# A change to a kernel

A Trainium2 kernel in raw Bass. Each change is traced through the code before it is run; then its result is given, and at the end why.

## The inputs

From the reference program:

~~~python
kernel_name = 'mk_metaformer_d2_conv_nchw512_r4_e0ccdc'
~~~

The reference program's inputs, by name, type and shape:

~~~text
x: float32 [16, 128, 24, 24]
L0_conv_codebook: float32 [1024]
L0_conv_bias: float32 [128]
L0_ffn_Wg: float32 [128, 8]
L0_ffn_W1: float32 [8, 128, 512]
L0_ffn_W2: float32 [8, 512, 128]
L1_conv_bias: float32 [128]
L1_conv_up_filter: float32 [12]
L1_conv_down_filter: float32 [12]
L1_ffn_router_w: float32 [128, 8]
L1_ffn_w1: float32 [8, 128, 256]
L1_ffn_w2: float32 [8, 256, 128]
L1_ffn_w3: float32 [8, 128, 256]
~~~

## The kernel

This version passes the check below. Parts that the changes do not touch are left out, as marked.

~~~python
from contextlib import ExitStack, contextmanager
import numpy as np
import concourse.bass as bass
from concourse import mybir
F32 = mybir.dt.float32
F32R = mybir.dt.float32r
BF16 = mybir.dt.bfloat16
I32 = mybir.dt.int32
U32 = mybir.dt.uint32
ALU = mybir.AluOpType
ACT = mybir.ActivationFunctionType
AX = mybir.AxisListType
P = 128
IMAGES, SIDE = 16, 24
PIXELS = SIDE * SIDE
TOKENS = IMAGES * PIXELS
TILES = TOKENS // P
EXPERTS = 8
FF = 512
BLOCKS = 2 * TILES + EXPERTS
TABLE = BLOCKS + 8
REGION = TOKENS + P
SPARE = TABLE - 2 * TILES
# ... lines 24 to 35 stand in the diff
IG = 4
IMAGE_GROUPS = IMAGES // IG
GROUPS = IMAGE_GROUPS * QT
NC = IG * P
CHOICES = 2 * IG
ANSWERS = GROUPS * TPX * CHOICES
FIR = 12
UP = 58
PAIRS = UP // 2
PPX = 2 * UP
# ... lines 46 to 57 left out
def pixels(q):
    return (ROWS if q < QT - 1 else SIDE - ROWS * (QT - 1)) * SIDE
# ... lines 60 to 62 left out
def need(eng, sem, value, beat=None):
    if isinstance(value, int) and value <= 0:
        return
    eng.wait_ge(sem, value)
    if beat is not None:
        eng.sem_inc(beat, 1)
def last_user(n, ring, turn):
    return n - ring if n >= ring else max(m for m in range(turn) if m % ring == n) - turn
def groups(eng, step, between=None):
    for q in range(QT):
        step(0, q)
    if between is not None:
        between()
    with eng.Fori(1, IMAGE_GROUPS) as ig:
        for q in range(QT):
            step(ig, q)
def before(ig, q):
    if q:
        return ig, q - 1
    return None if isinstance(ig, int) and ig == 0 else (ig - 1, QT - 1)
class Chain:
    def __init__(self, eng, sem, base=0):
        self.eng, self.sem, self.base, self.n = eng, sem, base, 0
    def after(self, ins, beat=None):
# ... lines 87 to 268 stand in the diff
        self.x = sb("x", [P, GROUPS, IG, P])
        self.ident = sb("ident", [P, P])
        self.before = sb("before", [P, P], BF16)
        self.ones = sb("ones", [P, P], BF16)
        self.blank = sb("blank", [P, EXPERTS, PAY])
        self.iota8 = sb("iota8", [P, CHOICES, EXPERTS])
        self.region = sb("region", [P, IG * EXPERTS])
        self.block_no = sb("block_no", [1, TABLE])
        self.dest = sb("dest", [P, GROUPS, CHOICES], I32)
        self.wg = sb("wg", [P, 2, EXPERTS])
        self.table = sb("table", [1, 2, TABLE], I32)
        self.gh = sb("gh", [P, N_UP * PPX], F32R)
        self.gl = sb("gl", [P, N_UP * PPX], F32R)
        self.down = sb("down", [P, N_DOWN * TPX])
class ExpertWeights:
    def __init__(self, nc, ctx, layer):
        sb = lambda n, d=F32: ctx.enter_context(nc.sbuf_tensor(f"{n}_{layer}", [P, EXPERTS * FF], d))
        self.w1h, self.w1l, self.w2 = sb("w1h", F32R), sb("w1l", F32R), sb("w2")
        self.w1f = self.w1l[:].bitcast(F32)
def weights_load(wt, eng, io, layer, w_in):
    k2 = FF // P if layer == 0 else FF // P // 2
    eng.dma_start(wt.w1f, io[f"w1_{layer}"].rearrange("p e f -> p (e f)")).then_inc(w_in, 16)
    eng.dma_start(wt.w2[:].rearrange("p (e k) -> p e k", e=EXPERTS)[:, :, 0:k2 * P],
                  io[f"w2_{layer}"].rearrange("p e c d -> p e (c d)")).then_inc(w_in, 16)
class Norm:
    def __init__(self, nc, ctx, sem, name, eps):
        sb = lambda n, s: ctx.enter_context(nc.sbuf_tensor(f"{name}_{n}", s, F32))
        self.nc, self.eps = nc, eps
        self.stats, self.mv = sb("stats", [P, IG, 6]), sb("mv", [P, IG, 2])
        self.rstd = sb("rstd", [P, IG])
        self.chain, self.beat = sem(f"{name}_chain"), sem(f"{name}_beat")
        self.var_ready, self.std_ready, self.applied = (sem(f"{name}_{n}") for n in ("var", "std", "applied"))
def norm_measure(m, dve, ig, q, x):
    nc, px, g = m.nc, pixels(q), QT * ig + q
    ch = Chain(dve, m.chain, NORM_STEPS * g)
    for t in range(IG):
        ins = nc.vector.bn_stats(m.stats[0:px, t, :], x[:, t, :])
    ch.after(ins, m.beat)
    for t in range(IG):
        ins = nc.vector.bn_aggr(m.mv[0:px, t, :], m.stats[0:px, t, :])
    ch.after(ins)
    nc.vector.tensor_scalar(m.rstd[0:px], m.mv[0:px, :, 1], m.eps, None, ALU.add).then_inc(m.var_ready, 1)
def norm_root(m, act, ig, q):
    px = pixels(q)
    need(act, m.var_ready, QT * ig + q + 1)
    m.nc.scalar.activation(m.rstd[0:px], m.rstd[0:px], ACT.Sqrt).then_inc(m.std_ready, 1)
def norm_scale(m, dve, ig, q):
    nc, px, g = m.nc, pixels(q), QT * ig + q
    ch = Chain(dve, m.chain, NORM_STEPS * g + 2)
    need(dve, m.std_ready, g + 1)
    ch.after(nc.vector.reciprocal(m.rstd[0:px], m.rstd[0:px]))
def norm_apply(m, dve, ig, q, out, x):
    px = pixels(q)
    for t in range(IG):
        ins = m.nc.vector.tensor_scalar(out[:, t, :], x[:, t, :], m.mv[0:px, t, 0:1], m.rstd[0:px, t:t + 1],
                                           ALU.subtract, ALU.mult)
    ins.then_inc(m.applied, 1)
class Router:
    def __init__(self, nc, ctx, sem, r, layer, xs):
        sb = lambda n, s, d=F32: ctx.enter_context(nc.sbuf_tensor(f"r{layer}_{n}", s, d))
        ps = lambda n: ctx.enter_context(nc.psum_tensor(f"r{layer}_ps_{n}", [P, 512], F32))
        self.nc, self.r, self.layer, self.xs = nc, r, layer, xs
        self.norm = Norm(nc, ctx, sem, f"ln{layer}", 1e-5)
# ... lines 332 to 349 left out
            sem(f"route_{n}") for n in ("chain", "pool_beat", "xn", "turned", "xnt", "logits", "picked", "gap", "exp",
                             "rank", "slot", "counted", "tail", "tails", "cleared", "dve_beat"))
# ... lines 352 to 355 left out
    px = pixels(q)
# ... lines 357 to 365 left out
    px = pixels(q)
    need(act, ro.norm.applied, QT * ig + q + 1)
    ro.nc.scalar.activation(ro.xn[0:px, q, 1, :, 0:P], ro.xn[0:px, q, 0, :, 0:P], ACT.Copy).then_inc(ro.xn_ready, 1)
def route_turn(ro, pe, ig, q):
    px, g = pixels(q), QT * ig + q
    need(pe, ro.norm.applied, g + 1)
    need(pe, ro.xnt_ready, g)
    for t in range(IG):
        ins = ro.nc.tensor.transpose(ro.ps_t[:, t * P:t * P + px], ro.xn[0:px, q, 0, t, 0:P], ro.r.ident[0:px, 0:px])
    ins.then_inc(ro.turned, 1)
def route_copy_turned(ro, act, ig, q):
    px, g = pixels(q), QT * ig + q
# ... lines 378 to 381 left out
def route_logits(ro, pe, ig, q):
    px, g = pixels(q), QT * ig + q
    need(pe, ro.xnt_ready, g + 1)
    need(pe, ro.picked_ready, g)
    for t in range(IG):
        ins = ro.nc.tensor.matmul(ro.ps_l[0:px, t * EXPERTS:(t + 1) * EXPERTS], ro.xnt[:, t, 0:px],
                                    ro.r.wg[:, ro.layer, :], start=True, stop=True)
    ins.then_inc(ro.logits_ready, 1)
def route_pick(ro, dve, ig, q):
    nc, px, g = ro.nc, pixels(q), QT * ig + q
    ch = Chain(dve, ro.chain, (PICK_STEPS + PLACE_STEPS) * g)
    need(dve, ro.logits_ready, g + 1, ro.dve_beat)
    cols = lambda t: ro.ps_l[0:px, t * EXPERTS:(t + 1) * EXPERTS]
    for t in range(IG):
        ins = nc.vector.max(ro.top[0:px, t, :], cols(t))
    ch.after(ins, ro.dve_beat)
    for t in range(IG):
        ins = nc.vector.max_index(ro.top_at[0:px, t, :], ro.top[0:px, t, :], cols(t))
# ... lines 400 to 409 left out
    px, g = pixels(q), QT * ig + q
# ... lines 411 to 413 left out
    nc, px, g = ro.nc, pixels(q), QT * ig + q
# ... lines 415 to 422 left out
def route_place(ro, dve, ig, q):
    nc, px, g = ro.nc, pixels(q), QT * ig + q
    ch = Chain(dve, ro.chain, (PICK_STEPS + PLACE_STEPS) * g + PICK_STEPS)
# ... lines 426 to 438 left out
    dve.sem_inc(ro.slot_ready, 1)
def route_scatter(ro, pool, ig, q):
    px, g = pixels(q), QT * ig + q
# ... lines 442 to 448 left out
def route_count_all(ro, pe):
    pe.wait_ge(ro.chain, (PICK_STEPS + PLACE_STEPS) * GROUPS)
    ro.nc.tensor.matmul(ro.ps_rank[:, 0:EXPERTS], ro.r.ones[:], ro.earlier[:], start=True, stop=True
                          ).then_inc(ro.counted, 1)
def route_make_table(ro, dve):
    nc, r = ro.nc, ro.r
    ch = Chain(dve, ro.chain, (PICK_STEPS + PLACE_STEPS) * GROUPS)
    dve.wait_ge(ro.counted, 1)
    ch.after(nc.vector.tensor_copy(ro.count[:], ro.ps_rank[:, 0:EXPERTS]))
    nc.vector.tensor_tensor(ro.tail_i[:], ro.count[0:1], r.region[0:1, 0:EXPERTS], ALU.add).then_inc(ro.tail_ready, 1)
# ... lines 459 to 465 left out
    block_no = r.block_no[:].unsqueeze(2).to_broadcast([1, TABLE, EXPERTS])
# ... lines 467 to 477 left out
    while shift < 8:
        n -= shift
        ch.after(nc.vector.scalar_tensor_tensor(t_e[:, 0:n], t_e[:, shift:shift + n], float(EXPERTS ** shift), t_e[:, 0:n],
                                                ALU.mult, ALU.add))
        shift *= 2
    nc.vector.tensor_copy(r.table[:, 1, 0:n], t_e[:, 0:n])
def route_store_tails(ro, sp):
    sp.wait_ge(ro.tail_ready, 1)
    for e in range(EXPERTS):
        end = sp.value_load(ro.tail_i[0:1, e:e + 1], min_val=0, max_val=EXPERTS * REGION - P)
        sp.dma_start(ro.xs[bass.ds(end, P), :], ro.r.blank[:, e, :]).then_inc(ro.tails, 16)
    sp.wait_ge(ro.tails, 16 * EXPERTS)
# ... lines 490 to 533 stand in the diff
                if last:
                    route_exponent(ro, act, *last)
                route_copy_rows(ro, act, ig, q)
                route_copy_turned(ro, act, ig, q)
            groups(act, step)
            route_exponent(ro, act, *LAST)
            act.wait_ge(w_in, 32)
# ... lines 541 to 557 stand in the diff
                    route_ranks(ro, pe, *last)
                route_turn(ro, pe, ig, q)
                route_logits(ro, pe, ig, q)
            groups(pe, step)
            route_ranks(ro, pe, *LAST)
# ... lines 563 to 573 stand in the diff
                norm_scale(ro.norm, dve, ig, q)
                route_normalise(ro, dve, ig, q)
                if last:
                    route_place(ro, dve, *last)
            groups(dve, step)
            route_pick(ro, dve, *LAST)
            dve.wait_ge(factors_in, 64)
            nc.vector.scalar_tensor_tensor(fa[:], fa[:], 4.0, fb[:], ALU.mult, ALU.mult).then_inc(g_ready, 1)
# ... lines 582 to 584 left out
            dve.wait_ge(gh_ready, 1)
            nc.vector.tensor_tensor(r.gl[:], fa[:], r.gh[:].bitcast(F32), ALU.subtract)
            dve.wait_ge(w_split, 1)
            nc.vector.tensor_tensor(wt.w1l[:], wt.w1f, wt.w1h[:].bitcast(F32), ALU.subtract)
def expert_phase(nc, r, wt, layer, xs, ys):
    chunks = FF // P if layer == 0 else FF // P // 2
    HID = chunks * P
    with ExitStack() as ctx:
        sb = lambda n, s, d=F32: ctx.enter_context(nc.sbuf_tensor(f"e{layer}_{n}", s, d))
        sem = ctx.enter_context(stage_semaphores(nc, f"e{layer}_"))
        ps = lambda n: [ctx.enter_context(nc.psum_tensor(f"e{layer}_ps_{n}{i}", [P, 512], F32)) for i in range(2)]
        U, AHEAD = 8, 7
        xg = sb("xg", [P, U, PAY])
        dest, weight = sb("dest", [P, U], I32), sb("weight", [P, U])
        xh, xl = sb("xh", [P, 2, P], F32R), sb("xl", [P, 2, P], F32R)
# ... lines 600 to 602 left out
        x_in = [sem(f"x_in{s}") for s in range(U)]
        stored = [sem(f"stored{s}") for s in range(U)]
# ... lines 605 to 616 left out
        def _(sp):
            row = lambda b: sp.value_load(r.table[0:1, 0, bass.ds(b, 1)], min_val=0, max_val=EXPERTS * REGION + (SPARE - 1) * P)
            def load(b, slot, again):
                start = row(b)
                if again:
                    sp.wait_ge(x_split, b - U + 1)
                sp.dma_start(xg[:, slot, :], xs[bass.ds(start, P), :]).then_inc(x_in[slot], 16)
            for s in range(AHEAD):
                load(s, s, False)
            def step(it, s, first):
# ... lines 627 to 629 left out
            for s in range(U):
                sp.wait_ge(x_in[s], 16 * (STEPS + (1 if s < AHEAD else 0)))
        @block.gpsimd
        def _(pool):
            def step(it, s, first):
                pool.wait_ge(y_ready, U * it + s + 1)
                pool.sem_inc(pool_beat, 1)
                nc.gpsimd.indirect_dma_start(ys, bass.IndirectOffsetOnAxis(ap=dest[:, s:s + 1], axis=0),
                                             y[:, s, :], None).then_inc(stored[s], 16)
            steps(pool, step)
            for s in range(U):
                pool.wait_ge(stored[s], 16 * STEPS)
        @block.tensor
        def _(pe):
# ... lines 644 to 647 left out
            def turn_x(b, s, turn_no, early):
                pe.wait_ge(x_in[s % U], 16 * (turn_no + 1))
# ... lines 650 to 661 left out
            def turn_h(b, s, early):
# ... lines 663 to 665 left out
                for c in range(chunks):
                    ins = nc.tensor.transpose(ps_ht[s % 2][:, c * P:(c + 1) * P], h[:, s % 2, c * P:(c + 1) * P], r.ident[:])
                ins.then_inc(h_turned, 1)
            def second_product(b, s, w, early):
# ... lines 670 to 672 left out
                for c in range(chunks):
                    ins = nc.tensor.matmul(ps_y[s % 2][:, 0:P], ht[:, s % 2, c * P:(c + 1) * P],
# ... lines 675 to 685 left out
            def step(it, s, first):
# ... lines 687 to 732 left out
            def split(b, s, turn_no, early):
                dve.wait_ge(x_turned, b + 1)
                if not early:
                    dve.wait_ge(h_ready, b - 1)
                i, slot = s % 2, s % U
                if not isinstance(turn_no, int) or turn_no:
                    dve.wait_ge(stored[slot], 16 * turn_no)
                nc.vector.tensor_copy(dest[:, slot:slot + 1], xg[:, slot, DEST:DEST + 1].bitcast(I32))
                nc.vector.tensor_copy(weight[:, slot:slot + 1], xg[:, slot, WEIGHT:WEIGHT + 1])
                nc.vector.tensor_copy(xh[:, i, :], ps_x[i][:, 0:P]).then_inc(hi_done, 1)
                dve.wait_ge(hi_done, b + 1)
                nc.vector.tensor_tensor(xl[:, i, :], ps_x[i][:, 0:P], xh[:, i, :].bitcast(F32), ALU.subtract
                                        ).then_inc(x_split, 1)
# ... lines 746 to 775 left out
        self.half, self.added, self.beat = sem("half"), sem("added"), sem("add_beat")
def answers_load(an, sp, ig, q):
    px, s = pixels(q), q % an.ring
# ... lines 779 to 782 left out
    px, s, g = pixels(q), q % an.ring, QT * ig + q
# ... lines 784 to 789 left out
def conv1_phase(nc, io, r, wt, xs, ys):
    with ExitStack() as ctx:
        sb = lambda n, s, d=F32: ctx.enter_context(nc.sbuf_tensor(f"c1_{n}", s, d))
        sem = ctx.enter_context(stage_semaphores(nc, "c1_"))
        ro = Router(nc, ctx, sem, r, 1, xs)
        an = Answers(nc, ctx, sem, r, ys, 2)
        lnc = Norm(nc, ctx, sem, "lnc", 1e-6)
        R = 10
        xf = sb("xf", [P, 2, NC])
        xh, xl = sb("xh", [P, QT, NC], F32R), sb("xl", [P, QT, NC], F32R)
        a, c = sb("a", [P, 2, NC]), sb("c", [P, R, NC])
        ps_y = [ctx.enter_context(nc.psum_tensor(f"c1_py{i}", [P, 512], F32)) for i in range(2)]
        ps_z = [ctx.enter_context(nc.psum_tensor(f"c1_pz{i}", [P, 512], F32)) for i in range(3)]
# ... lines 803 to 812 left out
        after = lambda n: [s + n for s in DOWN]
# ... lines 814 to 821 left out
            def turn(it):
                for n in range(PAIRS):
                    step(it, n)
# ... lines 825 to 850 left out
            def turn(ig):
                for q in range(QT):
                    add(ig + (q + AHEAD) // QT, (q + AHEAD) % QT)
                    route_scatter(ro, pool, ig, q)
# ... lines 855 to 864 left out
        def _(pe):
# ... lines 866 to 869 left out
            def up(ig, p):
# ... lines 871 to 879 left out
                for j, (m, k, q) in enumerate(parts):
                    ins = three(ps_y[p % 2][0:PPX, :], up_w(m), k, xh[0:k, q, :], xl[0:k, q, :], j == 0, j == len(parts) - 1)
                ins.then_inc(y_raw, 1)
            def down(ig, p):
                need(pe, y_clip, PAIRS * ig + p + 1)
                t, rho = divmod(p, ROWS)
                for q, m in ((t - 1, ROWS + rho), (t, rho)):
# ... lines 887 to 891 left out
                    ins = nc.tensor.matmul(ps_z[q % 3][0:rows, :], r.down[0:PPX, m * TPX:m * TPX + rows], c[0:PPX, p % R, :],
                                           start=p == ROWS * q, stop=p == last_pair(q))
                ins.then_inc(down_done, 1)
            def step(it, n):
# ... lines 896 to 909 left out
        def _(act):
            act.wait_ge(bias_in, 32)
            for q in range(QT):
                ins = nc.scalar.activation(xh[:, q], xf[:, 0], ACT.Copy)
            ins.then_inc(bias_high, 1)
            def high_x(ig, q):
                px = pixels(q)
                need(act, lnc.applied, QT * ig + q + 1)
                need(act, y_raw, PAIRS * (ig - 1) + last_pair(q) + 1)
                nc.scalar.activation(xh[0:px, q], xf[0:px, q % 2], ACT.Copy).then_inc(xh_ready, 1)
# ... lines 920 to 923 left out
            def step(it, n):
# ... lines 925 to 942 left out
        def _(dve):
            dve.wait_ge(bias_high, 1)
            for q in range(QT):
                ins = nc.vector.tensor_tensor(xl[:, q], xf[:, 0], xh[:, q].bitcast(F32), ALU.subtract)
# ... lines 947 to 951 left out
            def normalise(ig, q):
                px = pixels(q)
                need(dve, xl_ready, QT * ig + last_user(q, 2, QT) + 1)
                if isinstance(ig, int) and ig == 0 and q < 2:
                    dve.wait_ge(bias_split, 1)
                x = r.x[0:px, bass.ds(QT * ig + q, 1)].rearrange("p a t c -> p (a t) c")
                norm_apply(lnc, dve, ig, q, xf[0:px, q % 2].rearrange("p (t c) -> p t c", c=P), x)
            def low_x(ig, q):
                px = pixels(q)
                need(dve, xh_ready, QT * ig + q + 1)
                nc.vector.tensor_tensor(xl[0:px, q], xf[0:px, q % 2], xh[0:px, q].bitcast(F32), ALU.subtract
                                        ).then_inc(xl_ready, 1)
            def leaky(ig, p):
# ... lines 965 to 967 left out
                nc.vector.scalar_tensor_tensor(c[0:PPX, p % R, :], a[0:PPX, p % 2, :], 0.2, a[0:PPX, p % 2, :],
                                               ALU.mult, ALU.max).then_inc(y_leaky, 1)
# ... lines 970 to 972 left out
            def sum_z(ig, q):
# ... lines 974 to 976 left out
                nc.vector.scalar_tensor_tensor(x, ps_z[q % 3][0:px, :], GAIN, x, ALU.mult, ALU.add).then_inc(z_added, 1)
                need(dve, z_added, g + 1, ro.norm.beat)
                norm_measure(ro.norm, dve, ig, q, r.x[0:px, bass.ds(g, 1)].rearrange("p a t c -> p (a t) c"))
            def step(it, n):
# ... lines 981 to 1000 left out
            dve.wait_ge(w_split, 1)
            nc.vector.tensor_tensor(wt.w1l[:], wt.w1f, wt.w1h[:].bitcast(F32), ALU.subtract)
def combine_phase(nc, r, ys, out):
    with ExitStack() as ctx:
        sem = ctx.enter_context(stage_semaphores(nc, "m_"))
        an = Answers(nc, ctx, sem, r, ys, QT)
        stored = sem("stored")
# ... lines 1008 to 1015 left out
        def _(act):
            def store(ig, q):
                need(act, an.added, QT * ig + q + 1)
                act.dma_start(tile_of(out, ig, q), r.x[0:pixels(q), bass.ds(QT * ig + q, 1)].rearrange("p a t c -> p (a t) c")
                              ).then_inc(stored, 16)
            groups(act, store)
            act.wait_ge(stored, 16 * GROUPS)
def host_layouts(a):
# ... lines 1024 to 1048 stand in the diff
    io["wg1"] = np.asarray(a["L1_ffn_router_w"])
    io["w1_0"] = np.asarray(a["L0_ffn_W1"]).transpose(1, 0, 2)
    io["w2_0"] = np.asarray(a["L0_ffn_W2"]).reshape(EXPERTS, 4, P, P).transpose(2, 0, 1, 3)
    io["w1_1"] = np.concatenate([np.asarray(a["L1_ffn_w1"]), np.asarray(a["L1_ffn_w3"])], 2).transpose(1, 0, 2)
    io["w2_1"] = np.asarray(a["L1_ffn_w2"]).reshape(EXPERTS, 2, P, P).transpose(2, 0, 1, 3)
    p = np.arange(P)
    io["ident"] = np.eye(P, dtype=f32)
    io["before"] = (p[:, None] < p[None, :]).astype(f32)
# ... lines 1057 to 1060 left out
    blank = np.zeros((EXPERTS + SPARE, P, PAY), np.int32)
# ... lines 1062 to 1080 left out
    pix = (np.arange(P) < PPX)[:, None]
    fa, fb = np.zeros((P, N_DOWN, TPX), f32), np.zeros((P, N_DOWN, TPX), f32)
    for m in range(N_DOWN):
        kr, kc = 2 * (m - h[None, :]) + e[:, None], j[:, None] - 2 * w[None, :]
        fa[:, m] = np.where(pix & (kr >= 0) & (kr < FIR), fd[np.clip(FIR - 1 - kr, 0, FIR - 1)], 0)
        fb[:, m] = np.where(pix & (kc >= 0) & (kc < FIR), fd[np.clip(FIR - 1 - kc, 0, FIR - 1)], 0)
    io["down_a"], io["down_b"] = fa, fb
    io["bias1"] = np.ascontiguousarray(np.broadcast_to(np.asarray(a["L1_conv_bias"]), (1, IG, P))).reshape(1, NC)
# ... lines 1089 to 1102 stand in the diff
            conv1_phase(nc, io, r, wt, xs, ys)
            expert_phase(nc, r, wt, 1, xs, ys)
        combine_phase(nc, r, ys, out)
def kernel(**inputs):
    import concourse.bacc as bacc
    from concourse.bass_utils import run_bass_kernel_spmd
    nc = bacc.Bacc("TRN2", target_bir_lowering=False, num_devices=1)
    arrays = {f"in_{k}": v for k, v in host_layouts(inputs).items()}
    io = {k[3:]: nc.dram_tensor(k, v.shape, mybir.dt.from_np(v.dtype), kind="ExternalInput").ap() for k, v in arrays.items()}
# ... lines 1112 to 1115 left out
~~~

## The check

Each version is built for the chip and then run in the instruction-level simulator with its race detector on. The run must end, and the outputs must be finite and agree with the reference within bounds. A version can fail by a data race, a semaphore race, a deadlock, NaN or inf, wrong values, a read of memory that it has not written, or a refusal by the build. The simulator fills memory that was never written with NaN and refuses most reads of bytes that still belong to an earlier tile. The race detector takes semaphore waits and drains, with what follows from them, as order. Queue order serves between TensorE's matmuls and transposes, except in the row-tile case below; on another engine it does not order a compute instruction's write after an earlier compute instruction's read, whatever the distance. It also counts as data races, when nothing orders them, two engines on one PSUM bank and 32-partition quadrant, reads included; two matmuls from different row tiles of one tiling mode into one bank and quadrant; and two Pool instructions in which different Q7 cores both read or both write the same 16 partitions, the cores being counted from each operand's start partition. A wait on an engine's compute instruction covers its earlier compute instructions. Most reads of SBUF or PSUM bytes last written under another tensor's name are refused, padding included.

## Change 1, to the kernel above

~~~diff
--- before.py
+++ after.py
@@ -24,12 +24,15 @@
 PAY = 132
 DEST, WEIGHT = P, P + 1
 NORM_STEPS, PICK_STEPS, PLACE_STEPS = 3, 6, 4
-CGS, CIN, RPAD = 4, 32, 32
+CGS, CIN = 5, 26
+CP = CGS * SIDE
+LAST_CIN = P - CIN * (CGS - 1)
+LAST_P = (CGS - 1) * SIDE
 TAPS, HALO = 7, 3
 WPAD = SIDE + 2 * HALO
-NW = IMAGES * SIDE
-KLEN = TAPS * P
-WRING = 4
+NW = SIDE * IMAGES
+KLEN = TAPS * CP
+WRING, NRING = 4, 3
 ROWS = 5
 TPX = ROWS * SIDE
 QT = 5
@@ -87,182 +90,199 @@
         ins.then_inc(self.sem, 1)
         self.n += 1
         need(self.eng, self.sem, self.base + self.n, beat)
-def conv0_phase(nc, io, x1d):
+def conv0_phase(nc, io, r, xs, x):
     with ExitStack() as ctx:
         sb = lambda n, s, d=F32: ctx.enter_context(nc.sbuf_tensor(n, s, d))
         sem = ctx.enter_context(stage_semaphores(nc, ""))
-        x = sb("c0_x", [P, NW, CIN])
-        pad = sb("c0_pad", [P, CIN, IMAGES, WPAD])
-        sq = sb("c0_sq", [P, NW, CIN])
-        part = sb("c0_part", [P, NW])
-        rstd = sb("c0_rstd", [P, NW])
+        cen = sb("c0_cen", [P, NW, CIN])
+        part, rstd = sb("c0_part", [P, NW]), sb("c0_rstd", [P, NW])
         wring = sb("c0_w", [P, WRING, KLEN])
         wh, wl = sb("c0_wh", [P, 2, KLEN], F32R), sb("c0_wl", [P, 2, KLEN], F32R)
-        ph, pl = sb("c0_ph", [P, 2, IMAGES, WPAD], F32R), sb("c0_pl", [P, 2, IMAGES, WPAD], F32R)
-        tmp = sb("c0_tmp", [P, 2, NW])
-        bias = sb("c0_bias", [P, CIN])
-        mean_w = sb("c0_meanw", [P, P])
-        check = sb("c0_check", [P, 2, NW])
-        osign = sb("c0_osign", [P, 2])
+        nrm = sb("c0_nrm", [P, NRING, IMAGE_GROUPS, WPAD, IG])
+        ph, pl = sb("c0_ph", [P, 2, IMAGE_GROUPS, WPAD, IG], F32R), sb("c0_pl", [P, 2, IMAGE_GROUPS, WPAD, IG], F32R)
+        bias, check, osign = sb("c0_bias", [P, CIN]), sb("c0_check", [P, NW]), sb("c0_osign", [P, 2])
+        mean_w, before_f = sb("c0_meanw", [P, CP]), sb("before_f", [P, P])
+        sq = r.x[:].rearrange("p g t c -> p (g t c)")[:, 0:NW * CIN].rearrange("p (n c) -> p n c", c=CIN)
         ps_stat = [ctx.enter_context(nc.psum_tensor(f"c0_ps{i}", [P, 512], F32)) for i in range(4)]
         ps = [ctx.enter_context(nc.psum_tensor(f"c0_acc{i}", [P, 512], F32)) for i in range(4)]
-        mean_w_in = sem("c0_mean_w_in")
-        consts_in, x_in = sem("c0_consts_in"), [sem(f"c0_x_in{i}") for i in range(4)]
+        mean_w_in, consts_in, route_consts, blank_in = sem("c0_mean_w_in"), sem("c0_consts_in"), sem("c0_route_consts"), sem("c0_blank_in")
+        x_in = [sem(f"c0_x_in{i}") for i in range(4)]
         w_in = [sem(f"c0_w_in{i}") for i in range(WRING)]
-        padded, sums, mean_ready, centred = sem("c0_padded"), sem("c0_sums"), sem("c0_mean"), sem("c0_centred")
-        var_summed, var_ready, std_ready = sem("c0_var_summed"), sem("c0_var_ready"), sem("c0_std_ready")
-        squared, chain, rstd_ready, normed = sem("c0_squared"), sem("c0_chain"), sem("c0_rstd_ready"), sem("c0_normed")
-        acc_ready, acc_free, x1_ready, stored = sem("c0_acc_ready"), sem("c0_acc_free"), sem("c0_x1_ready"), sem("c0_stored")
-        w_free, high_ready, split_ready, act_beat = (sem(n) for n in ("c0_w_free", "c0_high", "c0_split", "c0_act_beat"))
+        (cleared, ones_set, summed, mean_ready, centred, squared, var_summed, var_ready, var_eps, std_ready, inverted, rstd_ready,
+         before_ready) = (sem("c0_" + n) for n in ("cleared", "ones", "summed", "mean", "centred", "squared", "var_summed", "var",
+                                                   "var_eps", "std", "inverted", "rstd", "before"))
+        wh_ready, w_free, normed, ph_ready, split_ready, acc_ready, scaled, acc_free = (
+            sem("c0_" + n) for n in ("wh", "w_free", "normed", "ph", "split", "acc", "scaled", "acc_free"))
         Q = NW // 4
-        PER_STORE = 8
+        quarter = lambda q: slice(q * Q, (q + 1) * Q)
         block = ctx.enter_context(nc.Block())
-        def store(eng, cg):
-            eng.wait_ge(x1_ready, CIN)
-            for n in range(0, IMAGES, PER_STORE):
-                eng.dma_start(
-                    x1d[:, n * SIDE:(n + PER_STORE) * SIDE, cg * CIN:(cg + 1) * CIN],
-                    x[cg * RPAD:cg * RPAD + SIDE, n * SIDE:(n + PER_STORE) * SIDE, :]).then_inc(stored, 16)
-        def normalise(vector, n):
-            v = pad[:, :, n, HALO:HALO + SIDE]
-            return vector.tensor_tensor(v, v, rstd[:, n * SIDE:(n + 1) * SIDE].unsqueeze(1).to_broadcast([P, CIN, SIDE]), ALU.mult)
         @block.sync
         def _(sp):
             for q in range(4):
-                sp.dma_start(x[:, q * Q:(q + 1) * Q, :], io["xh"][:, q * Q:(q + 1) * Q, :]).then_inc(x_in[q], 16)
-            with sp.Fori(0, CIN // WRING) as it:
-                for s in range(WRING):
-                    sp.wait_ge(w_free, WRING * it + s + 1)
-                    sp.dma_start(wring[:, s, :], io["w0"][bass.ds(WRING * it + s, 1)].rearrange("a p k -> p (a k)")
-                                 ).then_inc(w_in[s], 16)
-            store(sp, 0)
-            store(sp, 1)
-            sp.wait_ge(stored, 16 * IMAGES // PER_STORE * CGS)
+                sp.dma_start(x[0:CP, quarter(q), :], io["xh"][:, quarter(q), :]).then_inc(x_in[q], 16)
+            for i in range(CIN):
+                if i >= WRING:
+                    sp.wait_ge(w_free, i - WRING + 1)
+                sp.dma_start(wring[0:CP, i % WRING, :], io["w0"][i]).then_inc(w_in[i % WRING], 16)
+            sp.wait_ge(route_consts, 16 * 9)
+            sp.wait_ge(blank_in, 16)
         @block.gpsimd
         def _(pool):
-            nc.gpsimd.memset(pad[:, :, :, 0:HALO], 0.0).then_inc(padded, 1)
-            nc.gpsimd.memset(pad[:, :, :, HALO + SIDE:], 0.0).then_inc(padded, 1)
-            for q in range(4):
-                pool.wait_ge(rstd_ready, q + 1)
-                normalise(nc.gpsimd, 4 * q + 3).then_inc(normed, 1)
+            nc.gpsimd.memset(sq[LAST_P:CP, :, LAST_CIN:CIN], 0.0).then_inc(cleared, 1)
+            pool.wait_ge(cleared, 1)
+            nc.gpsimd.memset(nrm[:, :, :, 0:HALO, :].rearrange("p s g w t -> p (s g) w t"), 0.0).then_inc(cleared, 1)
+            nc.gpsimd.memset(nrm[:, :, :, HALO + SIDE:, :].rearrange("p s g w t -> p (s g) w t"), 0.0).then_inc(cleared, 1)
+            nc.gpsimd.memset(r.ones[:], 1.0).then_inc(ones_set, 1)
+            pool.wait_ge(cleared, 3)
+            pool.wait_ge(ones_set, 1)
+            pool.wait_ge(rstd_ready, 1)
+            for i in range(CIN):
+                if i >= NRING:
+                    pool.wait_ge(split_ready, i - NRING + 1)
+                nc.gpsimd.tensor_tensor(nrm[0:CP, i % NRING, :, HALO:HALO + SIDE, :].rearrange("p g w t -> p g (w t)"),
+                                        cen[0:CP, :, i].rearrange("p (g n) -> p g n", g=IMAGE_GROUPS),
+                                        rstd[0:CP, :].rearrange("p (g n) -> p g n", g=IMAGE_GROUPS), ALU.mult).then_inc(normed, 1)
         @block.scalar
         def _(act):
-            act.dma_start(mean_w[:], io["mean_w"]).then_inc(mean_w_in, 16)
-            act.wait_ge(x_in[1], 16)
-            for dst, name in ((bias[:], "bias0"), (check[:], "check"), (osign[:], "osign")):
+            act.dma_start(mean_w[0:CP], io["mean_w"]).then_inc(mean_w_in, 16)
+            for dst, name in ((bias[0:CP], "bias0"), (check[0:CP], "check"), (osign[0:CP], "osign")):
                 act.dma_start(dst, io[name]).then_inc(consts_in, 16)
+            for dst, name in ((r.ident[:], "ident"), (before_f[:], "before"), (r.region[:], "region"),
+                              (r.wg[:, 0, :], "wg0"), (r.wg[:, 1, :], "wg1"), (r.block_no[:], "block_no"), (r.dest[:], "dest")):
+                act.dma_start(dst, io[name]).then_inc(route_consts, 16)
+            act.dma_start(r.iota8[:].rearrange("p a e -> p (a e)"), io["iota8"]).then_inc(route_consts, 16)
+            act.dma_start(r.blank[:].rearrange("p e c -> p (e c)"), io["blank"]).then_inc(route_consts, 16)
+            act.dma_start(xs[EXPERTS * REGION:, :], io["blank_rows"]).then_inc(blank_in, 16)
+            def square(q):
+                act.wait_ge(centred, q + 1)
+                nc.scalar.activation(sq[0:CP, quarter(q), 0:LAST_CIN], cen[0:CP, quarter(q), 0:LAST_CIN], ACT.Square)
+                nc.scalar.activation(sq[0:LAST_P, quarter(q), LAST_CIN:CIN], cen[0:LAST_P, quarter(q), LAST_CIN:CIN], ACT.Square
+                                     ).then_inc(squared, 1)
+            def high_w(i):
+                act.wait_ge(w_in[i % WRING], 16 * (i // WRING + 1))
+                if i >= 2:
+                    act.wait_ge(acc_ready, i - 1)
+                nc.scalar.activation(wh[0:CP, i % 2], wring[0:CP, i % WRING], ACT.Copy).then_inc(wh_ready, 1)
+            def high_x(i):
+                act.wait_ge(normed, i + 1)
+                nc.scalar.activation(ph[0:CP, i % 2], nrm[0:CP, i % NRING], ACT.Copy).then_inc(ph_ready, 1)
+            def scale_out(i):
+                act.wait_ge(acc_ready, i + 1)
+                acc = ps[i % 4][0:CP, 0:NW].rearrange("p (a b t) -> p a b t", b=2, t=IG)
+                for odd in range(2):
+                    ins = nc.scalar.activation(acc[:, :, odd, :], acc[:, :, odd, :], ACT.Identity, bias=bias[0:CP, i:i + 1],
+                                               scale=osign[0:CP, (i + odd) % 2:(i + odd) % 2 + 1])
+                ins.then_inc(scaled, 1)
             for q in range(4):
-                act.wait_ge(centred, q + 1)
-                src = pad[:, :, 4 * q:4 * q + 4, HALO:HALO + SIDE].rearrange("p c n w -> p n w c")
-                for k in range(4):
-                    ins = nc.scalar.activation(sq[:, q * Q + k * SIDE:q * Q + (k + 1) * SIDE, :], src[:, k], ACT.Square)
-                ins.then_inc(squared, 1)
-            for q in range(4):
-                act.wait_ge(var_ready, q + 1)
-                cols = slice(q * Q, (q + 1) * Q)
-                nc.scalar.activation(rstd[:, cols], rstd[:, cols], ACT.Sqrt).then_inc(std_ready, 1)
-            act.wait_ge(normed, 8)
-            act.wait_ge(padded, 2)
-            with act.Fori(0, CIN // WRING) as it:
-                for s in range(WRING):
-                    act.wait_ge(w_in[s], 16 * it + 16)
-                    act.sem_inc(act_beat, 1)
-                    act.wait_ge(acc_ready, WRING * it + s + 1)
-                    act.sem_inc(act_beat, 1)
-                    nc.scalar.activation(wh[:, s % 2], wring[:, s], ACT.Copy)
-                    nc.scalar.activation(ph[:, s % 2], pad[:, bass.ds(WRING * it + s, 1)].rearrange("p a n w -> p (a n) w"), ACT.Copy
-                                         ).then_inc(high_ready, 1)
-            store(act, 2)
-            store(act, 3)
+                square(q)
+            act.wait_ge(var_eps, 1)
+            nc.scalar.activation(rstd[0:CP], rstd[0:CP], ACT.Sqrt).then_inc(std_ready, 1)
+            for i in range(2):
+                high_w(i)
+            act.wait_ge(cleared, 3)
+            high_x(0)
+            act.wait_ge(consts_in, 48)
+            for i in range(CIN):
+                if i + 1 < CIN:
+                    if i + 1 >= 2:
+                        high_w(i + 1)
+                    high_x(i + 1)
+                if i:
+                    scale_out(i - 1)
+            scale_out(CIN - 1)
         @block.tensor
         def _(pe):
             pe.wait_ge(mean_w_in, 16)
             def mean(q):
-                pe.wait_ge(sums, q + 1)
-                nc.tensor.matmul(ps_stat[q][:, 0:Q], mean_w[:], part[:, q * Q:(q + 1) * Q], start=True, stop=True
+                pe.wait_ge(summed, q + 1)
+                nc.tensor.matmul(ps_stat[q][0:CP, 0:Q], mean_w[0:CP], part[0:CP, quarter(q)], start=True, stop=True
                                  ).then_inc(mean_ready, 1)
             def variance(q):
-                pe.wait_ge(squared, q + 1)
-                for c in range(CIN):
-                    ins = nc.tensor.matmul(ps_stat[q][:, 0:Q], mean_w[:], sq[:, q * Q:(q + 1) * Q, c], start=c == 0, stop=c == CIN - 1)
-                ins.then_inc(var_summed, 1)
-            mean(0)
-            mean(1)
+                pe.wait_ge(var_summed, q + 1)
+                nc.tensor.matmul(ps_stat[q][0:CP, Q:2 * Q], mean_w[0:CP], part[0:CP, quarter(q)], start=True, stop=True
+                                 ).then_inc(var_ready, 1)
             for q in range(4):
-                if q < 2:
-                    mean(q + 2)
-                variance(q)
-            pe.sem_inc(acc_ready, 2)
-            with pe.Fori(0, CIN // WRING) as it:
-                for s in range(WRING):
-                    pe.wait_ge(split_ready, WRING * it + s + 1)
-                    pe.wait_ge(acc_free, WRING * it + s + 1)
-                    h = s % 2
-                    parts = ((wl, ph), (wh, pl), (wh, ph))
-                    for n in range(3 * TAPS):
-                        kw, (w, v) = n // 3, parts[n % 3]
-                        ins = nc.tensor.matmul(ps[s][:, 0:NW], w[:, h, kw * P:(kw + 1) * P], v[:, h, :, kw:kw + SIDE],
-                                               start=n == 0, stop=n == 3 * TAPS - 1)
-                    ins.then_inc(acc_ready, 1)
+                mean(q)
+                if q >= 2:
+                    variance(q - 2)
+            variance(2)
+            variance(3)
+            for i in range(CIN):
+                h = i % 2
+                pe.wait_ge(split_ready, i + 1)
+                if i >= 4:
+                    pe.wait_ge(acc_free, i - 3)
+                parts = ((wh, ph), (wl, ph), (wh, pl))
+                for n in range(3 * TAPS):
+                    kw, (w, v) = n // 3, parts[n % 3]
+                    ins = nc.tensor.matmul(ps[i % 4][0:CP, 0:NW], w[0:CP, h, kw * CP:(kw + 1) * CP], v[0:CP, h, :, kw:kw + SIDE, :].rearrange("p g w t -> p g (w t)"),
+                                           start=n == 0, stop=n == 3 * TAPS - 1)
+                ins.then_inc(acc_ready, 1)
         @block.vector
         def _(dve):
-            dve.sem_inc(acc_free, WRING)
-            dve.sem_inc(w_free, WRING)
-            ch = Chain(dve, chain)
             def add_up(q):
-                cols = slice(q * Q, (q + 1) * Q)
                 dve.wait_ge(x_in[q], 16)
-                nc.vector.tensor_reduce(part[:, cols], x[:, cols, :], AX.X, ALU.add).then_inc(sums, 1)
+                nc.vector.tensor_reduce(part[0:CP, quarter(q)], x[0:CP, quarter(q), :], AX.X, ALU.add).then_inc(summed, 1)
             def centre(q):
                 dve.wait_ge(mean_ready, q + 1)
-                for k in range(4):
-                    c = slice(q * Q + k * SIDE, q * Q + (k + 1) * SIDE)
-                    ins = nc.vector.tensor_tensor(
-                        pad[:, :, 4 * q + k, HALO:HALO + SIDE].rearrange("p c w -> p w c"), x[:, c, :],
-                        ps_stat[q][:, k * SIDE:(k + 1) * SIDE].unsqueeze(2).to_broadcast([P, SIDE, CIN]), ALU.subtract)
-                ins.then_inc(centred, 1)
+                nc.vector.tensor_tensor(cen[0:CP, quarter(q), :], x[0:CP, quarter(q), :],
+                                        ps_stat[q][0:CP, 0:Q].unsqueeze(2).to_broadcast([CP, Q, CIN]), ALU.subtract
+                                        ).then_inc(centred, 1)
+            def sum_squares(q):
+                if q == 0:
+                    dve.wait_ge(cleared, 1)
+                dve.wait_ge(squared, q + 1)
+                nc.vector.tensor_reduce(part[0:CP, quarter(q)], sq[0:CP, quarter(q), :], AX.X, ALU.add).then_inc(var_summed, 1)
+            def add_eps(q):
+                dve.wait_ge(var_ready, q + 1)
+                return nc.vector.tensor_scalar(rstd[0:CP, quarter(q)], ps_stat[q][0:CP, Q:2 * Q], 1e-6, None, ALU.add)
+            def low_w(i):
+                dve.wait_ge(wh_ready, i + 1)
+                nc.vector.tensor_tensor(wl[0:CP, i % 2], wring[0:CP, i % WRING], wh[0:CP, i % 2].bitcast(F32), ALU.subtract
+                                        ).then_inc(w_free, 1)
+            def low_x(i):
+                dve.wait_ge(ph_ready, i + 1)
+                nc.vector.tensor_tensor(pl[0:CP, i % 2], nrm[0:CP, i % NRING], ph[0:CP, i % 2].bitcast(F32), ALU.subtract
+                                        ).then_inc(split_ready, 1)
+            def add_out(i):
+                dve.wait_ge(scaled, i + 1)
+                nc.vector.tensor_tensor(x[0:CP, :, i], ps[i % 4][0:CP, 0:NW], x[0:CP, :, i], ALU.add).then_inc(acc_free, 1)
             add_up(0)
-            for q in range(4):
-                if q < 3:
-                    add_up(q + 1)
-                centre(q)
+            add_up(1)
+            centre(0)
+            add_up(2)
+            centre(1)
+            sum_squares(0)
+            add_up(3)
+            centre(2)
+            sum_squares(1)
+            centre(3)
+            sum_squares(2)
+            add_eps(0)
+            add_eps(1)
+            sum_squares(3)
+            add_eps(2)
+            add_eps(3).then_inc(var_eps, 1)
+            dve.wait_ge(route_consts, 16 * 9)
+            nc.vector.tensor_copy(r.before[:], before_f[:]).then_inc(before_ready, 1)
             dve.wait_ge(consts_in, 48)
-            for q in range(4):
-                cols = slice(q * Q, (q + 1) * Q)
-                dve.wait_ge(var_summed, q + 1)
-                nc.vector.tensor_scalar(rstd[:, cols], ps_stat[q][:, 0:Q], 1e-6, None, ALU.add).then_inc(var_ready, 1)
-                dve.wait_ge(std_ready, q + 1)
-                ch.after(nc.vector.reciprocal(rstd[:, cols], rstd[:, cols]))
-                ch.after(nc.vector.tensor_tensor(rstd[:, cols], rstd[:, cols], check[:, 0, cols], ALU.mult))
-                dve.sem_inc(rstd_ready, 1)
-                for k in range(3):
-                    ins = normalise(nc.vector, 4 * q + k)
-                ins.then_inc(normed, 1)
-            dve.wait_ge(normed, 8)
-            def split(i, s):
-                h = s % 2
-                dve.wait_ge(high_ready, i + 1)
-                nc.vector.tensor_tensor(wl[:, h], wring[:, s % WRING], wh[:, h].bitcast(F32), ALU.subtract).then_inc(w_free, 1)
-                nc.vector.tensor_tensor(pl[:, h], pad[:, bass.ds(i, 1)].rearrange("p a n w -> p (a n) w"), ph[:, h].bitcast(F32),
-                                        ALU.subtract).then_inc(split_ready, 1)
-            base = ch.n
-            def turn(it, last):
-                step = Chain(dve, chain, base + 2 * WRING * it)
-                for s in range(WRING):
-                    i = WRING * it + s
-                    if not (last and s == WRING - 1):
-                        split(i + 1, s + 1)
-                    dve.wait_ge(acc_ready, i + 3)
-                    step.after(nc.vector.scalar_tensor_tensor(tmp[:, s % 2, :], ps[s][:, 0:NW], osign[:, s % 2:s % 2 + 1],
-                                                              check[:, 1, :], ALU.mult, ALU.mult))
-                    dve.sem_inc(acc_free, 1)
-                    xr = x[:, :, bass.ds(i, 1)].rearrange("p n a -> p (n a)")
-                    step.after(nc.vector.scalar_tensor_tensor(xr, tmp[:, s % 2, :], bias[:, bass.ds(i, 1)], xr, ALU.add, ALU.add))
-                    dve.sem_inc(x1_ready, 1)
-            split(0, 0)
-            with dve.Fori(0, CIN // WRING - 1) as it:
-                turn(it, False)
-            turn(CIN // WRING - 1, True)
+            dve.wait_ge(std_ready, 1)
+            nc.vector.reciprocal(rstd[0:CP], rstd[0:CP]).then_inc(inverted, 1)
+            dve.wait_ge(inverted, 1)
+            nc.vector.tensor_tensor(rstd[0:CP], rstd[0:CP], check[0:CP], ALU.mult).then_inc(rstd_ready, 1)
+            low_w(0)
+            low_w(1)
+            low_x(0)
+            for i in range(CIN):
+                if i + 1 < CIN:
+                    if i + 1 >= 2:
+                        low_w(i + 1)
+                    low_x(i + 1)
+                if i:
+                    add_out(i - 1)
+            add_out(CIN - 1)
+            dve.wait_ge(acc_free, CIN)
+            dve.wait_ge(before_ready, 1)
 class Routing:
     def __init__(self, nc, ctx):
         sb = lambda n, s, d=F32: ctx.enter_context(nc.sbuf_tensor(n, s, d))
@@ -490,44 +510,45 @@
 def route_finish(ro, pool):
     for q in range(QT):
         pool.wait_ge(ro.scattered[q], 16 * CHOICES * IMAGE_GROUPS)
-def route0_phase(nc, io, r, wt, xs, src):
+def route0_phase(nc, io, r, wt, xs, c0_x, x1d):
     with ExitStack() as ctx:
         sem = ctx.enter_context(stage_semaphores(nc, "r0_"))
         ro = Router(nc, ctx, sem, r, 0, xs)
         fa, fb = (ctx.enter_context(nc.sbuf_tensor(n, [P, N_UP * PPX], F32)) for n in ("factor_a", "factor_b"))
-        before_f = ctx.enter_context(nc.sbuf_tensor("before_f", [P, P], F32))
         down_b = ctx.enter_context(nc.sbuf_tensor("down_b", [P, N_DOWN * TPX], F32))
         x_in = [sem(f"x_in{q}") for q in range(QT)]
-        consts_in, blank_in, init, w_in, w_split, factors_in, g_ready, gh_ready, blank_out = (
-            sem(n) for n in ("consts_in", "blank_in", "init", "w_in", "w_split", "factors_in", "g", "gh", "blank_out"))
+        x_out = [sem(f"x_out{ig}") for ig in range(IMAGE_GROUPS)]
+        w_in, w_split, factors_in, g_ready, gh_ready = (sem(n) for n in ("w_in", "w_split", "factors_in", "g", "gh"))
         block = ctx.enter_context(nc.Block())
         LAST = (IMAGE_GROUPS - 1, QT - 1)
         @block.sync
         def _(sp):
+            for ig in range(IMAGE_GROUPS):
+                sp.dma_start(x1d[ig].rearrange("p w t c -> p (w t) c"), c0_x[0:CP, ig * SIDE * IG:(ig + 1) * SIDE * IG, :]
+                             ).then_inc(x_out[ig], 16)
             def load(ig, q):
-                px = pixels(q)
-                need(sp, ro.norm.applied, QT * (ig - 1) + q + 1)
-                for row in range(px // SIDE):
-                    sp.dma_start(r.x[row * SIDE:(row + 1) * SIDE, bass.ds(QT * ig + q, 1)].rearrange("p a t c -> p (a t) c"),
-                                 src[ROWS * q + row].rearrange("(n w) c -> w n c", w=SIDE)[:, bass.ds(IG * ig, IG), :]
-                                 ).then_inc(x_in[q], 16)
+                if q == 0:
+                    sp.wait_ge(x_out[ig], 16)
+                if ig:
+                    sp.wait_ge(ro.norm.applied, QT * (ig - 1) + q + 1)
+                for row in range(pixels(q) // SIDE):
+                    for cg in range(CGS):
+                        cw = CIN if cg < CGS - 1 else LAST_CIN
+                        sp.dma_start(r.x[row * SIDE:(row + 1) * SIDE, QT * ig + q, :, cg * CIN:cg * CIN + cw],
+                                     x1d[ig, cg * SIDE + ROWS * q + row, :, :, 0:cw]).then_inc(x_in[q], 16)
             def load_weights():
                 for dst, name in ((fa, "up_a"), (fb, "up_b"), (r.down, "down_a"), (down_b, "down_b")):
                     sp.dma_start(dst[:], io[name].rearrange("p m k -> p (m k)")).then_inc(factors_in, 16)
                 weights_load(wt, sp, io, 0, w_in)
-            groups(sp, load, load_weights)
-            sp.wait_ge(blank_in, 16)
+            for q in range(QT):
+                load(0, q)
+            load_weights()
+            for ig in range(1, IMAGE_GROUPS):
+                for q in range(QT):
+                    load(ig, q)
             route_store_tails(ro, sp)
         @block.scalar
         def _(act):
-            for dst, name in ((r.ident[:], "ident"), (before_f[:], "before"), (r.region[:], "region"),
-                              (r.wg[:, 0, :], "wg0"), (r.wg[:, 1, :], "wg1")):
-                act.dma_start(dst, io[name]).then_inc(consts_in, 16)
-            act.dma_start(r.iota8[:].rearrange("p a e -> p (a e)"), io["iota8"]).then_inc(consts_in, 16)
-            act.dma_start(r.block_no[:], io["block_no"]).then_inc(consts_in, 16)
-            act.dma_start(r.dest[:], io["dest"]).then_inc(consts_in, 16)
-            act.dma_start(r.blank[:].rearrange("p e c -> p (e c)"), io["blank"]).then_inc(blank_in, 16)
-            act.dma_start(xs[EXPERTS * REGION:, :], io["blank_rows"]).then_inc(blank_out, 16)
             def step(ig, q):
                 last = before(ig, q)
                 norm_root(ro.norm, act, ig, q)
@@ -541,17 +562,13 @@
             nc.scalar.activation(wt.w1h[:], wt.w1f, ACT.Copy).then_inc(w_split, 1)
             act.wait_ge(g_ready, 1)
             nc.scalar.activation(r.gh[:], fa[:], ACT.Copy).then_inc(gh_ready, 1)
-            act.wait_ge(blank_out, 16)
         @block.gpsimd
         def _(pool):
-            nc.gpsimd.memset(r.ones[:], 1.0).then_inc(init, 1)
             route_clear(ro, pool)
             groups(pool, lambda ig, q: route_scatter(ro, pool, ig, q))
             route_finish(ro, pool)
         @block.tensor
         def _(pe):
-            pe.wait_ge(consts_in, 16 * 8)
-            pe.wait_ge(init, 2)
             def step(ig, q):
                 last = before(ig, q)
                 if last:
@@ -563,11 +580,9 @@
             route_count_all(ro, pe)
         @block.vector
         def _(dve):
-            dve.wait_ge(consts_in, 16 * 8)
-            nc.vector.tensor_copy(r.before[:], before_f[:]).then_inc(init, 1)
             def step(ig, q):
                 last = before(ig, q)
-                need(dve, x_in[q], 16 * (pixels(q) // SIDE) * (ig + 1), ro.norm.beat)
+                need(dve, x_in[q], 16 * CGS * (pixels(q) // SIDE) * (ig + 1), ro.norm.beat)
                 norm_measure(ro.norm, dve, ig, q, r.x[0:pixels(q), bass.ds(QT * ig + q, 1)].rearrange("p a t c -> p (a t) c"))
                 if last:
                     route_pick(ro, dve, *last)
@@ -1024,25 +1039,28 @@
     f32 = np.float32
     x = np.asarray(a["x"])
     io = {}
-    xh = np.zeros((CGS, RPAD, IMAGES, SIDE, CIN), f32)
-    xh[:, :SIDE] = x.reshape(IMAGES, CGS, CIN, SIDE, SIDE).transpose(1, 3, 0, 4, 2)
-    io["xh"] = xh.reshape(P, NW, CIN)
+    xp = np.zeros((IMAGES, CGS * CIN, SIDE, SIDE), f32)
+    xp[:, :P] = x
+    io["xh"] = xp.reshape(IMAGE_GROUPS, IG, CGS, CIN, SIDE, SIDE).transpose(2, 4, 0, 5, 1, 3).reshape(CP, NW, CIN)
     c = np.arange(P).reshape(P, 1, 1)
     kh, kw = np.arange(TAPS).reshape(1, TAPS, 1), np.arange(TAPS).reshape(1, 1, TAPS)
     idx = (c * 1337 + kh * 7919 + kw * 2971 + 3 * 104729) % 1024
-    taps = np.asarray(a["L0_conv_codebook"])[idx].reshape(CGS, CIN, TAPS, TAPS)
-    w0 = np.zeros((CIN, CGS, RPAD, TAPS, CGS, RPAD), f32)
+    taps = np.zeros((CGS * CIN, TAPS, TAPS), f32)
+    taps[:P] = np.asarray(a["L0_conv_codebook"])[idx]
+    taps = taps.reshape(CGS, CIN, TAPS, TAPS)
+    w0 = np.zeros((CIN, CGS, SIDE, TAPS, CGS, SIDE), f32)
     for ho in range(SIDE):
         for hi in range(max(0, ho - HALO), min(SIDE, ho + HALO + 1)):
             for g in range(CGS):
                 w0[:, g, hi, :, g, ho] = taps[g, :, hi - ho + HALO, :]
-    io["w0"] = w0.reshape(CIN, P, KLEN)
-    b = np.asarray(a["L0_conv_bias"]).reshape(CGS, 1, CIN)
-    io["bias0"] = np.ascontiguousarray(np.broadcast_to(b, (CGS, RPAD, CIN))).reshape(P, CIN)
-    row = np.arange(P) % RPAD
-    io["mean_w"] = ((row[:, None] == row[None, :]) & (row < SIDE)[:, None] & (row < SIDE)[None, :]).astype(f32) / f32(P)
-    col = np.arange(NW) % SIDE
-    io["check"] = np.stack([1.0 - 2.0 * ((row[:, None] + col) % 2), 1.0 - 2.0 * (col % 2) + 0 * row[:, None]], 1).astype(f32)
+    io["w0"] = w0.reshape(CIN, CP, KLEN)
+    b = np.zeros((CGS * CIN,), f32)
+    b[:P] = np.asarray(a["L0_conv_bias"])
+    io["bias0"] = np.ascontiguousarray(np.broadcast_to(b.reshape(CGS, 1, CIN), (CGS, SIDE, CIN))).reshape(CP, CIN)
+    row = np.arange(CP) % SIDE
+    io["mean_w"] = (row[:, None] == row[None, :]).astype(f32) / f32(P)
+    col = np.arange(NW) // IG % SIDE
+    io["check"] = (1.0 - 2.0 * ((row[:, None] + col) % 2)).astype(f32)
     sgn = 1.0 - 2.0 * (row % 2)
     io["osign"] = np.stack([-sgn, sgn], 1).astype(f32)
     io["wg0"] = np.asarray(a["L0_ffn_Wg"])
@@ -1089,14 +1107,15 @@
     return {k: np.ascontiguousarray(v) for k, v in io.items()}
 def metaformer(nc, io, out):
     dram = lambda n, rows, cols: nc.dram_tensor(n, (rows, cols), F32).ap()
-    x1 = nc.dram_tensor("x1", (SIDE, NW, P), F32).ap()
+    x1 = nc.dram_tensor("x1", (IMAGE_GROUPS, CP, SIDE, IG, CIN), F32).ap()
     xs, ys = dram("routed", EXPERTS * REGION + SPARE * P, PAY), dram("answers", ANSWERS + (EXPERTS + SPARE) * P, P)
-    conv0_phase(nc, io, x1)
     with ExitStack() as ctx:
         r = Routing(nc, ctx)
         with ExitStack() as inner:
+            x = inner.enter_context(nc.sbuf_tensor("c0_x", [P, NW, CIN], F32))
+            conv0_phase(nc, io, r, xs, x)
             wt = ExpertWeights(nc, inner, 0)
-            route0_phase(nc, io, r, wt, xs, x1)
+            route0_phase(nc, io, r, wt, xs, x, x1)
             expert_phase(nc, r, wt, 0, xs, ys)
         with ExitStack() as inner:
             wt = ExpertWeights(nc, inner, 1)
~~~

### Trace

1. Hunks in order.
   - Constants: `CGS, CIN = 5, 26`, so `CP` = 120, `LAST_CIN` = 24, `LAST_P` = 96, `KLEN` = 840; `NRING` = 3.
   - `conv0_phase`: rewritten and unrolled. `sq` becomes a view of `r.x`, `cen` and `nrm` are new, ACT rescales PSUM in place, the route constants load here, and `x` comes from the caller.
   - `route0_phase`: constant loads and their waits removed. SP stores `c0_x` to `x1d` and reloads `r.x` row by row per channel group, on `x_out` and `x_in`.
   - Vector wait there: `16 * CGS * (pixels(q) // SIDE) * (ig + 1)`.
   - `host_layouts`: new layouts with two zero channels.
   - `metaformer`: `x1` reshaped, `c0_x` held in `inner`.

2. Layout. `xh` transposes to (cg, h, ig, w, t, c), so column n = 96·ig + 4·w + t. `nrm` is [ring, 4, 30, 4], and `cen[0:CP, :, i]` split as g=4, n=96 lands in (w t) at w = 3..26. The matmul window `kw:kw + SIDE` gives 4·24·4 = 384 columns, under 512. `w0` reshapes (26, 5, 24, 7, 5, 24) to (26, 120, 840), and a tap slice is 120 columns. These agree.

3. Signs. Formerly the factor was osign[i%2]·(−1)^w. Now `(a b t)` with t=4, b=2 makes b = w%2, because 96·ig/4 is even, and `osign[(i + odd) % 2]` flips for odd w. Channel c = 26·cg + i has the parity of i. `check` uses `col = n // IG % SIDE` = w. The bias is added after the sign in both versions.

4. Do the padded channels spoil the statistics? `x` is zero at channels 128 and 129, so the sums are unaffected and `mean_w` divides by 128. `cen` there is −mean, but squares skip partitions 96..119 at channels 24..25, which Pool zeroes. `sum_squares(0)` waits `cleared` 1; Pool waits 1 before its other memsets, so only the first memset can meet it. Padded taps are zero and the input finite, so the padded outputs stay finite.

5. `sq` bytes: 384·26 = 9984 of 20·4·128 = 10240 elements, written and read under `r.x`. Squares cover 0..119 for channels 0..23 and 0..95 for 24..25; with the memset, every element reduced is written.

6. Pool cores: the `sq` memset starts at partition 96, so its core 0 is on 96..111, unlike later operands starting at 0. `pool.wait_ge(cleared, 1)` separates them; all the rest start at 0.

7. Statistics order. DVE runs add_up 0, 1, centre 0, add_up 2, centre 1, sum_squares 0, add_up 3, centre 2, sum_squares 1, centre 3, sum_squares 2. PE runs mean 0, 1, 2, variance 0, mean 3, variance 1, 2, 3. centre(2) needs `mean_ready` 3, which precedes variance 0. centre(3) needs 4, behind variance 0, whose `var_summed` 1 was already issued. No cycle.
   Bank q: centre(q) reads columns 0:96 before `centred`, `squared` and `var_summed`, and only then does variance(q) write 96:192. `add_eps(q)` waits `var_ready` q+1. The Trainium skill's PSUM page says collisions count per bank and quadrant; these waits order every pair. `part` is overwritten by sum_squares(q) only after `mean_ready` returned to DVE.

8. `rstd`: `var_eps` sits on the last add_eps and covers the earlier ones; Sqrt, `std_ready`, reciprocal, `inverted`, multiply, `rstd_ready`. `route_consts` gets 7 + 2 = 9 DMAs, matching 16·9; `consts_in` gets 3, matching 48.

9. Main loop, first trips. ACT: high_w 0, 1, high_x 0, then 1. DVE: low_w 0, 1, low_x 0, 1. PE product 0 needs `split_ready` 1. At i=1 ACT's high_w(2) waits `acc_ready` 1, then `normed` 3 (Pool free through i=2), then scale_out(0). DVE's low_w(2) waits `wh_ready` 3, so `wl[0]` is rewritten after product 0; `pl[0]` likewise by `ph_ready` 3.
   Is `wh[0]` overwritten while low_w(0) still reads it? `split_ready` 1 comes after low_w(0) on DVE and gates product 0, so `acc_ready` 1 covers it.
   Middle, i=10: Pool writes slot 1 after `split_ready` 8, meaning low_x(7) finished, and low_x(7) followed high_x(7). `wring` slot 2 refills after `w_free` 7, low_w(6). Product 10 waits `acc_free` 7, add_out(6), in bank 2.
   Last, i=25: high_w waits `acc_ready` 24 and `w_in[1]` 112; slot 1 holds i=1,5,…,25, seven loads, 112.

10. Accumulator banks: product i, scale_out(i) after `acc_ready` i+1, add_out(i) after `scaled` i+1, product i+4 after `acc_free` i+1. The two ACT writes use disjoint columns, 4-byte, legal in PSUM. Every product opens with `start=n == 0` over all 384 columns. add_out takes one PSUM input and one SBUF input.

11. Does add_out's write of `x` follow the earlier DVE reads by more than queue order? centre(q) → `centred` → ACT → `squared`, which DVE awaited. add_up is closed through `mean_ready`. Closed by those waits.

12. End of block: DVE waits `acc_free` 26 and `before_ready`; SP waits the route constants and blank rows. That replaces the removed `consts_in`, `blank_in`, `init` and `blank_out`; `ones` was awaited by Pool. Routing thus begins with its constants written, taking the blocks as ordered one after another, which the phases already require of `r`.

13. Reload. `x1d[ig]` is [120, 24, 4, 26], stored from 96·26 contiguous elements. SP waits `x_out[ig]` before reading, as the Trainium skill's DMA page requires. A row load moves [24, 4, cw] into channels 26·cg, with cw = 24 last, ending at 128. `x_in[q]` gains 16·5·rows per image group (rows 5, or 4 at q=4), equal to the wait. Loads for ig ≥ 1 wait `norm.applied` 5(ig−1)+q+1, so no two groups share counts in flight. SP needs nothing from DVE for ig=0, then loads the weights, as before.

14. Space. conv0's own tensors with `c0_x`: 79872 + 3072 + 13440 + 13440 + 5760 + 7680 + 2640 = 125904 bytes. Routing's visible part is near 54 KB, plus `gh`, `gl` of unseen `N_UP`. In route0, weights 49152, `c0_x` 39936 and the rest leave room unless `N_UP` exceeds about 17; that total rests on left-out lines. PSUM in conv0 is 8 banks exactly.

15. Weighing. No printed line shows a fault. The riskiest access is ACT's in-place rescale in accumulator banks shared with PE and DVE, closed by `acc_ready`, `scaled` and `acc_free`; the remaining doubt is SBUF space in route0. The forecast is a pass.

Verdict before the run: it passes the check (chance of passing: 83 in 100).

### Result

The version passed the check. It also gave the right result on a Trainium2 chip.

## Why change 1 passed

A near version read memory that it had not written, or went out of bounds:

~~~text
RuntimeError: Attempt to read data for sbuf tensor c0_nrm (id: 27) accessed memory that's partially uninitialized
~~~

From that version to this one:

~~~diff
--- before.py
+++ after.py
@@ -166,5 +166,5 @@
             def high_x(i):
                 act.wait_ge(normed, i + 1)
-                nc.scalar.activation(ph[:, i % 2], nrm[:, i % NRING], ACT.Copy).then_inc(ph_ready, 1)
+                nc.scalar.activation(ph[0:CP, i % 2], nrm[0:CP, i % NRING], ACT.Copy).then_inc(ph_ready, 1)
             def scale_out(i):
                 act.wait_ge(acc_ready, i + 1)
@@ -243,5 +243,5 @@
             def low_x(i):
                 dve.wait_ge(ph_ready, i + 1)
-                nc.vector.tensor_tensor(pl[:, i % 2], nrm[:, i % NRING], ph[:, i % 2].bitcast(F32), ALU.subtract
+                nc.vector.tensor_tensor(pl[0:CP, i % 2], nrm[0:CP, i % NRING], ph[0:CP, i % 2].bitcast(F32), ALU.subtract
                                         ).then_inc(split_ready, 1)
             def add_out(i):
@@ -530,4 +530,6 @@
                 if q == 0:
                     sp.wait_ge(x_out[ig], 16)
+                if ig:
+                    sp.wait_ge(ro.norm.applied, QT * (ig - 1) + q + 1)
                 for row in range(pixels(q) // SIDE):
                     for cg in range(CGS):
~~~

The place where it could most easily have broken is the width of the reads of `nrm`. Pool's two halo memsets cover all 128 partitions, but the body, `nrm[0:CP, i % NRING, :, HALO:HALO + SIDE, :]`, is written on `CP` = 120 only. So partitions 120..127 hold zeros in the halo columns and never-written bytes in columns 3..26.

The near version read `nrm[:, i % NRING]` in both `high_x` and `low_x`, and the run was refused: `c0_nrm ... partially uninitialized`. "Partially" fits the zeroed halos. The message does not name the instruction; likely it is `high_x(0)`, since `low_x` waits for `ph_ready`. This version reads `nrm[0:CP, i % NRING]` in both, after `normed` and `cleared` 3, so every byte read was written. The third hunk, SP's wait on `ro.norm.applied`, guards the `x_in` counts in `route0_phase`; it does not touch `nrm` and plays no part in this message.

The rule, that memory never written must as a rule not be read, comes from the check and the message. The products take only `v[0:CP, ...]`, so the extra rows would have reached no output; no chip run of the near version is shown.

The trace in hindsight. The forecast was right. Steps 2 and 9 came nearest: step 2 checked the columns of `nrm` and step 9 its ring slots, but neither set the partitions read by `high_x` and `low_x` against the 120 that Pool writes, which is what the near version got wrong. Step 15 named the in-place PSUM rescale as riskiest instead; its waits do hold. Step 12 took the blocks as ordered, and step 14 rested on left-out lines: "near 54 KB" needs the unseen `N_DOWN`, and the limit on `N_UP` is a guess. The pass settles the space doubt: the kernel builds.

To carry over. When a change narrows a layout below 128 partitions, set the partition range of every read of each buffer beside the range its writers fill, counting memsets of halos separately from the body.
